# A change to a kernel

A Trainium2 kernel in Tile for eight cores. Each change is traced through the code before it is run; then its result is given, and at the end why.

## The inputs

From the reference program:

~~~python
kernel_name = 'mk_seq_preln_d1_jaxref_r4_fa48b6'
_drawn_inputs = setup_float32
def setup_float32(seed: int=0):
    np.random.seed(seed)
    _w = jnp.asarray
    def _L0_attn_setup():
        import jax, jax.numpy as jnp
        import numpy as np
        H = 16
        W = 128
        NEG = -1000000000.0
        key = jax.random.key(0)
        k1, k2 = jax.random.split(key)
        x = jax.random.normal(k1, (4, 1024, 256), dtype=jnp.float32)
        w_qkv = jax.random.normal(k2, (256, 768), dtype=jnp.float32) * 0.02
        return {'x': x, 'w_qkv': w_qkv}
    _L0_attn_in = _L0_attn_setup()
    def _L0_ffn_setup():
        import jax, jax.numpy as jnp
        import numpy as np
        ALPHA = 1.702
        LIMIT = 7.0
        K = 2
        key = jax.random.key(0)
        ks = jax.random.split(key, 4)
        B, S, H, E, I = (1, 256, 256, 8, 256)
        return {'hidden_states': jax.random.normal(ks[0], (B, S, H), jnp.float32), 'router_weight': jax.random.normal(ks[1], (E, H), jnp.float32), 'router_bias': jnp.zeros((E,), jnp.float32), 'gate_up_proj': jax.random.normal(ks[2], (E, H, 2 * I), jnp.float32) * 0.02, 'gate_up_bias': jnp.zeros((E, 2 * I), jnp.float32), 'down_proj': jax.random.normal(ks[3], (E, I, H), jnp.float32) * 0.02, 'down_bias': jnp.zeros((E, H), jnp.float32)}
    _L0_ffn_in = _L0_ffn_setup()
    _d = {'L0_attn_x': _L0_attn_in['x'], 'L0_attn_w_qkv': _L0_attn_in['w_qkv'], 'L0_ffn_router_weight': _L0_ffn_in['router_weight'], 'L0_ffn_router_bias': _L0_ffn_in['router_bias'], 'L0_ffn_gate_up_proj': _L0_ffn_in['gate_up_proj'], 'L0_ffn_gate_up_bias': _L0_ffn_in['gate_up_bias'], 'L0_ffn_down_proj': _L0_ffn_in['down_proj'], 'L0_ffn_down_bias': _L0_ffn_in['down_bias']}
    _x0 = _d['L0_attn_x']
    _d['L0_attn_x'] = jax.random.normal(jax.random.fold_in(jax.random.key(0), 1), (32, 512, 256), dtype=_x0.dtype)
    del _x0
    return _d
def setup_float32(seed=0):
    import zlib
    import numpy as np
    out = dict(_drawn_inputs(seed))
    spreads = {'L0_ffn_router_bias': (0.0, 2.0),
     'L0_ffn_gate_up_bias': (0.0, 0.439),
     'L0_ffn_down_bias': (0.0, 0.1)}
    factors = {'L0_attn_w_qkv': 2.871}
    for name, (base, spread) in spreads.items():
        noise = np.random.default_rng([zlib.crc32(name.encode()), seed]).standard_normal(out[name].shape)
        drawn = base * np.exp(spread * noise) if base else spread * noise
        out[name] = jnp.asarray(drawn.astype(out[name].dtype))
    for name, factor in factors.items():
        out[name] = (out[name] * factor).astype(out[name].dtype)
    return out
def setup_inputs():
    return {k: jnp.asarray(v).astype(jnp.bfloat16) for k, v in setup_float32(0).items()}
~~~

## The kernel

This version passes the check below. Parts that the changes do not touch are left out, as marked.

~~~python
import math
import ml_dtypes
import numpy as np
from concourse import bass, mybir
from concourse.libnrt import PhysicalAddress
from concourse.replica_groups import get_dma_mask_from_physical, logical_to_physical_core_id
BF = mybir.dt.bfloat16
FP16 = mybir.dt.float16
F32 = mybir.dt.float32
I32 = mybir.dt.int32
U32 = mybir.dt.uint32
U16 = mybir.dt.uint16
ACT = mybir.ActivationFunctionType
OP = mybir.AluOpType
AX = mybir.AxisListType
POOL = mybir.EngineType.Pool
NSEQ = 4
L = 512
NT = L // 128
D = 256
H = 16
NE = 8
BLOCKS = [[0, 1], [2, 3]]
NB = len(BLOCKS)
TS = 128
GT = 6
MAXB = max(len(b) for b in BLOCKS)
EPS = 1e-5
ALPHA = 1.702
LIMIT = 7.0
GLU_LIMIT = ALPHA * LIMIT / (1 + math.exp(-ALPHA * LIMIT))
SAFE = (1e-30, 1e20)
def input_shard_spec():
    return {}
def _consts():
# ... lines 36 to 42 left out
    groups = {
        "b": (np.float32, {
# ... lines 45 to 48 left out
            "iota": np.tile(p, (128, 1)),
            "iota8": np.tile(np.arange(8), (128, 1)),
        }),
        "h": (np.float32, {"spread": spread.reshape(128, 1024)}),
        "f": (np.float32, {
            "par": np.stack([(p // 16) % 2 == 0, (p // 16) % 2 == 1], 1),
            "iota8f": np.tile(np.arange(8), (128, 1)),
            "tstart": np.tile(np.arange(2 * MAXB * NT + NE - 1) * TS, (128, 1)),
# ... lines 57 to 68 left out
def _phys(logical):
    return PhysicalAddress.from_phys(logical_to_physical_core_id(logical))
def plain(tc, ins, out):
    nc = tc.nc
    V, PE, A = nc.vector, nc.tensor, nc.scalar
# ... lines 74 to 76 left out
        tc.psum_pool(name="fp", bufs=2) as fp,
    ):
        def const(v, name):
            src = nc.inline_tensor(np.ascontiguousarray(v).astype(ml_dtypes.bfloat16))
            t = fw.tile(list(v.shape), BF, name=name)
            nc.sync.dma_start(out=t[:], in_=src[:, :])
            return t
        ident, ones = const(np.eye(128), "f_ident"), const(np.ones((1, 128)), "f_ones")
        iota8 = const(np.tile(np.arange(8.0), (128, 1)), "f_iota8")
        wqkv = fw.tile([128, 2, 768], BF, name="f_wqkv")
        nc.sync.dma_start(out=wqkv[:], in_=ins["L0_attn_w_qkv"][:, :].rearrange("(k p) f -> p k f", p=128))
        gu = fw.tile([128, 2, NE, 512], BF, name="f_gu")
        dn = fw.tile([128, 2, NE, D], BF, name="f_dn")
# ... lines 90 to 93 left out
        gub, dnb = fw.tile([1, NE, 512], BF, name="f_gub"), fw.tile([1, NE, D], BF, name="f_dnb")
        nc.sync.dma_start(out=gub[:], in_=ins["L0_ffn_gate_up_bias"][:, :].rearrange("(o e) f -> o e f", o=1))
        nc.sync.dma_start(out=dnb[:], in_=ins["L0_ffn_down_bias"][:, :].rearrange("(o e) f -> o e f", o=1))
        rb, rw = fw.tile([1, NE], BF, name="f_rb"), fw.tile([128, D], BF, name="f_rw")
# ... lines 98 to 100 left out
        rwT = fw.tile([128, 2, NE], BF, name="f_rwT")
        pt = fp.tile([128, 2, 128], BF, name="f_pr", tag="t")
        for k in range(2):
            PE.transpose(pt[:, k], rw[:, k * 128 : (k + 1) * 128], ident[:])
        V.tensor_copy(out=rwT[:], in_=pt[:, :, 0:NE])
        def normed_T(src, name):
            st, mv = fs.tile([128, NT, 6], F32, name="f_st"), fs.tile([128, NT, 2], F32, name="f_mv")
            xh = fs.tile([128, NT, D], BF, name="f_xh")
            res = fs.tile([128, 2, L], BF, name=name)
            sd = fs.tile([128, NT, 1], F32, name="f_sd")
            for t in range(NT):
                V.bn_stats(out=st[:, t], in_=src[:, t])
                V.bn_aggr(out=mv[:, t], in_=st[:, t])
            V.tensor_scalar(out=sd[:], in0=mv[:, :, 1:2], scalar1=EPS, scalar2=None, op0=OP.add)
            A.activation(out=sd[:], in_=sd[:], func=ACT.Sqrt)
            V.reciprocal(out=sd[:], in_=sd[:])
            for t in range(NT):
                V.tensor_scalar(
                    out=xh[:, t], in0=src[:, t], scalar1=mv[:, t, 0:1], scalar2=sd[:, t], op0=OP.subtract, op1=OP.mult
                )
                pt = fp.tile([128, 2, 128], BF, name="f_pt", tag="t")
                for k in range(2):
                    PE.transpose(pt[:, k], xh[:, t, k * 128 : (k + 1) * 128], ident[:])
                V.tensor_copy(out=res[:, :, t * 128 : (t + 1) * 128], in_=pt[:])
            return res
        with tc.For_i(0, nseq, 1) as i:
            x = fs.tile([128, NT, D], BF, name="f_x")
            nc.sync.dma_start(out=x[:], in_=x_in[bass.ds(i, 1)].rearrange("o (t p) d -> p (o t) d", p=128))
            xT = normed_T(x, "f_xT")
            v = fs.tile([128, NT, D], BF, name="f_v")
            for t in range(NT):
                pv = fp.tile([128, D], F32, name="f_pv", tag="a")
                for k in range(2):
                    PE.matmul(pv[:], xT[:, k, t * 128 : (t + 1) * 128], wqkv[:, k, 512:768], start=k == 0, stop=k == 1)
                V.tensor_copy(out=v[:, t], in_=pv[:])
            x1 = fs.tile([128, NT, D], F32, name="f_x1")
            V.tensor_copy(out=x1[:], in_=x[:])
            for h in range(H):
                qk = fs.tile([16, 2, L], BF, name="f_qk")
                for o in range(2):
                    pq = fp.tile([16, L], F32, name="f_pq", tag="a")
                    for k in range(2):
                        c = o * 256 + h * 16
                        PE.matmul(pq[:], wqkv[:, k, c : c + 16], xT[:, k], start=k == 0, stop=k == 1)
                    V.tensor_copy(out=qk[:, o], in_=pq[:])
                for n in range(NT):
                    k0, k1 = max(n - 1, 0), min(n + 2, NT)
                    w = (k1 - k0) * 128
                    sc = fp.tile([128, 384], F32, name="f_sc", tag="s")
                    PE.matmul(sc[:, 0:w], qk[:, 0, n * 128 : (n + 1) * 128], qk[:, 1, k0 * 128 : k1 * 128], start=True, stop=True)
                    mx = fs.tile([128, 1], F32, name="f_mx")
                    V.reduce_max(out=mx[:], in_=sc[:, 0:w], axis=AX.X)
                    V.tensor_scalar(out=mx[:], in0=mx[:], scalar1=-0.25, scalar2=None, op0=OP.mult)
                    pe = fs.tile([128, 384], BF, name="f_pe")
                    A.activation(out=pe[:, 0:w], in_=sc[:, 0:w], func=ACT.Exp, bias=mx[:], scale=0.25)
                    sm = fs.tile([128, 1], F32, name="f_sm")
                    V.reduce_sum(out=sm[:], in_=pe[:, 0:w], axis=AX.X)
                    V.reciprocal(out=sm[:], in_=sm[:])
                    pt = fp.tile([128, 3, 128], BF, name="f_pp", tag="t")
                    pT = fs.tile([128, 3, 128], BF, name="f_pT")
                    for j in range(k1 - k0):
                        PE.transpose(pt[:, j], pe[:, j * 128 : (j + 1) * 128], ident[:])
                    V.tensor_copy(out=pT[:, 0 : k1 - k0], in_=pt[:, 0 : k1 - k0])
                    pa = fp.tile([128, 16], F32, name="f_pa", tag="a")
                    for j in range(k1 - k0):
                        PE.matmul(pa[:], pT[:, j], v[:, k0 + j, h * 16 : (h + 1) * 16], start=j == 0, stop=j == k1 - k0 - 1)
                    o = x1[:, n, h * 16 : (h + 1) * 16]
                    V.scalar_tensor_tensor(out=o, in0=pa[:], scalar=sm[:], in1=o, op0=OP.mult, op1=OP.add)
            x2T = normed_T(x1, "f_x2T")
            pw = fs.tile([128, NT, NE], F32, name="f_pw")
            for t in range(NT):
                tok = slice(t * 128, (t + 1) * 128)
                pl = fp.tile([128, NE], F32, name="f_pl", tag="a")
                for k in range(2):
                    PE.matmul(pl[:], x2T[:, k, tok], rwT[:, k], start=k == 0, stop=False)
                PE.matmul(pl[:], ones[:], rb[:], start=False, stop=True)
                lg, top = fs.tile([128, NE], F32, name="f_lg"), fs.tile([128, 8], F32, name="f_top")
                idx, idf = fs.tile([128, 8], U32, name="f_idx"), fs.tile([128, 8], F32, name="f_idf")
# ... lines 179 to 182 left out
                nm, ev = fs.tile([128, 1], F32, name="f_nm"), fs.tile([128, 8], F32, name="f_ev")
                V.tensor_scalar(out=nm[:], in0=top[:, 0:1], scalar1=-1.0, scalar2=None, op0=OP.mult)
                A.activation(out=ev[:], in_=top[:], func=ACT.Exp, bias=nm[:])
                V.reduce_sum(out=nm[:], in_=ev[:], axis=AX.X)
                V.reciprocal(out=nm[:], in_=nm[:])
                V.tensor_scalar(out=ev[:], in0=ev[:], scalar1=nm[:], scalar2=None, op0=OP.mult)
                w2 = fs.tile([128, NE], F32, name="f_w2")
# ... lines 190 to 194 left out
            for t in range(NT):
                tok = slice(t * 128, (t + 1) * 128)
                for e in range(NE):
                    pg = fp.tile([128, 512], F32, name="f_pg", tag="s")
                    for k in range(2):
                        PE.matmul(pg[:], x2T[:, k, tok], gu[:, k, e], start=k == 0, stop=False)
                    PE.matmul(pg[:], ones[:], gub[:, e], start=False, stop=True)
                    gate, sg, up = (fs.tile([128, D], F32, name=f"f_{q}") for q in ("gate", "sg", "up"))
                    ac = fs.tile([128, D], BF, name="f_ac")
                    V.tensor_scalar(out=gate[:], in0=pg[:, 0:256], scalar1=LIMIT, scalar2=None, op0=OP.min)
                    A.activation(out=sg[:], in_=gate[:], func=ACT.Sigmoid, scale=ALPHA)
                    V.tensor_tensor(out=gate[:], in0=gate[:], in1=sg[:], op=OP.mult)
                    V.tensor_scalar(out=up[:], in0=pg[:, 256:512], scalar1=-LIMIT, scalar2=LIMIT, op0=OP.max, op1=OP.min)
                    V.scalar_tensor_tensor(out=ac[:], in0=up[:], scalar=1.0, in1=gate[:], op0=OP.add, op1=OP.mult)
                    pt = fp.tile([128, 2, 128], BF, name="f_pc", tag="t")
                    acT = fs.tile([128, 2, 128], BF, name="f_acT")
                    for k in range(2):
                        PE.transpose(pt[:, k], ac[:, k * 128 : (k + 1) * 128], ident[:])
                    V.tensor_copy(out=acT[:], in_=pt[:])
                    py = fp.tile([128, D], F32, name="f_py", tag="a")
                    for k in range(2):
                        PE.matmul(py[:], acT[:, k], dn[:, k, e], start=k == 0, stop=False)
                    PE.matmul(py[:], ones[:], dnb[:, e], start=False, stop=True)
                    V.scalar_tensor_tensor(out=x1[:, t], in0=py[:], scalar=pw[:, t, e : e + 1], in1=x1[:, t], op0=OP.mult, op1=OP.add)
            ob = fs.tile([128, NT, D], BF, name="f_ob")
            V.tensor_copy(out=ob[:], in_=x1[:])
            nc.sync.dma_start(out=out[bass.ds(i, 1)].rearrange("o (t p) d -> p (o t) d", p=128), in_=ob[:])
def kernel(tc, ins, outs):
# ... lines 223 to 228 left out
    out = outs[0]
    es = ExitStack()
    with es:
        P = lambda name, bufs=1: es.enter_context(tc.sbuf_pool(name=name, bufs=bufs))
        cpool = P("consts")
        pers = P("pers")
        seqp = P("seq", 2)
        small = P("small", 4)
        moe = P("moe", 3)
        xgp = P("xgp", 4)
        ygp = P("ygp", 2)
        blk = P("blk", 1)
        ps_m = es.enter_context(tc.psum_pool(name="ps_m", bufs=3))
        ps_av = es.enter_context(tc.psum_pool(name="ps_av", bufs=1))
        es_exp, es_sc = ExitStack(), ExitStack()
        expp = es_exp.enter_context(tc.sbuf_pool(name="exp", bufs=14))
        ps_sc = es_sc.enter_context(tc.psum_pool(name="ps_sc", bufs=2))
        pid = nc.sync.partition_id()
        xs = [pers.tile([128, NT, D], BF, name=f"x{s}") for s in range(NSEQ)]
        def load_x(s):
            nc.sync.dma_start(
                out=xs[s][:],
                in_=x_in[bass.ds(pid * NSEQ + s, 1)].rearrange("o (t p) d -> p (o t) d", p=128),
            )
        load_x(0)
        cst = {}
        tables = _consts()
        def load_consts(g, dt, np_dt):
            off, table = tables[g]
            src = nc.inline_tensor(table.astype(np_dt))
            t = cpool.tile([128, table.shape[1]], dt, name=f"c_{g}")
            nc.scalar.dma_start(out=t[:], in_=src[:, :])
            for k, (o, n) in off.items():
                cst[k] = t[:, o : o + n]
        load_consts("b", BF, ml_dtypes.bfloat16)
        load_consts("f", F32, np.float32)
        wqkv = cpool.tile([128, 2, 768], BF, name="wqkv")
        nc.scalar.dma_start(out=wqkv[:], in_=w_in[:, :].rearrange("(k p) f -> p k f", p=128))
        ident, upper, ones, rowb = (cst[k] for k in ("ident", "upper", "ones", "rowb"))
        par = cst["par"]
        kz = [pers.tile([128, 2, 4, L], BF, name=f"kz{i}") for i in range(2)]
        for f in range(2):
            nc.vector.memset(kz[0][:, f], 0.0)
            nc.gpsimd.memset(kz[1][:, f], 0.0)
        mhalf = cpool.tile([128, NT, 1], F32, name="mhalf")
        nc.gpsimd.memset(mhalf[:], -0.5)
        for s in range(1, NSEQ):
            load_x(s)
        vaug = [pers.tile([128, H, 17], BF, name=f"vaug{i}") for i in range(NSEQ * NT)]
        wall = cpool.tile([128, NE, 1536], BF, name="wall")
        wgu = wall[:, :, 0:1024].rearrange("p e (k f) -> p e k f", k=2)
        wdn = wall[:, :, 1024:1536].rearrange("p e (k f) -> p e k f", k=2)
        dnb = cpool.tile([128, NE, D], BF, name="dnb")
        rwT = cpool.tile([128, 2, NE], BF, name="rwT")
        def load_router():
            rw = cpool.tile([128, D], BF, name="rw")
            nc.gpsimd.memset(rw[:], 0.0)
            nc.sync.dma_start(out=rw[0:NE], in_=rw_in[:, :])
            rlast = cpool.tile([128, 1], F32, name="rlast")
# ... lines 288 to 291 left out
            pt = ps_m.tile([128, 2, 128], BF, name="pt_rw", tag="m")
# ... lines 293 to 295 left out
        def load_experts():
# ... lines 297 to 301 left out
            gub = cpool.tile([NE, 512], BF, name="gub")
            nc.sync.dma_start(out=gub[:], in_=gub_in[:, :])
            nc.gpsimd.tensor_scalar(out=gub[:, 256:512], in0=gub[:, 256:512], scalar1=1.0, scalar2=None, op0=OP.add)
            for h in range(2):
                wlast = ygp.tile([128, 4, 512], BF, name="wlast", tag="yg")
# ... lines 307 to 321 left out
        x2T = [pers.tile([128, len(q) * L, 2], BF, name=f"x2T{b}") for b, q in enumerate(BLOCKS)]
        recs = pers.tile([128, NSEQ * NT, H], F32, name="recs")
        top = [
            [blk.tile([128, len(q) * NT, 8], dt, name=f"top{b}{n}") for n, dt in (("v", F32), ("i", U32))]
# ... lines 326 to 328 left out
        stage = [nc.dram_tensor(f"stage{s}", [128, 7, NT, D], BF)[:, :, :, :] for s in range(3)]
        stage += [pers.tile([128, 7, NT, D], BF, name=f"stage{s}") for s in range(3, NSEQ)]
        flag = pers.tile([128, 1], F32, name="flag")
        flags = pers.tile([128, 7, 1], F32, name="flags")
        NROW = NSEQ * NT * H
        nc.gpsimd.memset(flags[:], float(NROW))
        V = nc.vector
        last = {}
        def behind(inst, other):
            tc.add_manual_dep(
                inst, other.name,
                mybir.DependencyInfo(mybir.DependencyClass.NoSync, mybir.DependencyReason.DATA), reason="order",
            )
        def ordered(one):
            if "dve" in last:
                behind(one.ins, last["dve"])
            return one
        def layernorm(src, dst, by, split):
            st = small.tile([128, NT, 6], F32, name="st")
            mv = small.tile([128, NT, 2], F32, name="mv")
            rs = small.tile([128, NT, 1], F32, name="rs")
            ve = small.tile([128, NT, 1], F32, name="ve")
            for t in range(NT):
                ordered(V.bn_stats(out=st[:, t], in_=src[:, t]))
                V.bn_aggr(out=mv[:, t], in_=st[:, t])
            for ts in [slice(0, NT - 1), slice(NT - 1, NT)] if split else [slice(0, NT)]:
                V.tensor_scalar(out=ve[:, ts], in0=mv[:, ts, 1:2], scalar1=EPS, scalar2=None, op0=OP.add)
                last["pow"] = nc.gpsimd.tensor_tensor(out=rs[:, ts], in0=ve[:, ts], in1=mhalf[:, ts], op=OP.pow).ins
            yield 2
            for t in range(NT):
                one = by.tensor_scalar(
                    out=dst[:, t], in0=src[:, t], scalar1=mv[:, t, 0:1], scalar2=rs[:, t], op0=OP.subtract, op1=OP.mult
                )
                if by is V:
                    ordered(one)
            last.setdefault("dve", one.ins)
        pre = {}
        def pre_attn(s):
            xh = seqp.tile([128, NT, D], BF, name="xh")
            yield from layernorm(xs[s], xh, nc.gpsimd if s == 1 else V, False)
            yield 2
            pt = ps_m.tile([128, 2, L], BF, name="pt", tag="m")
            for k in range(2):
                for t in range(NT):
                    nc.tensor.transpose(pt[:, k, t * 128 : (t + 1) * 128], xh[:, t, k * 128 : (k + 1) * 128], ident)
                if k == 0:
                    yield 1
            xT = seqp.tile([128, 2, L], BF, name="xT")
            nc.vector.tensor_copy(out=xT[:], in_=pt[:])
            yield 2
            kT = seqp.tile([128, 2, L], BF, name="kT")
            qe = seqp.tile([128, 2, 2, L], BF, name="qe")
            pre[s] = (kz[s % 2], qe)
            for f in range(2):
                pk = ps_m.tile([128, L], F32, name="pk", tag="m")
                for k in range(2):
                    nc.tensor.matmul(pk[:], wqkv[:, k, 256 + f * 128 : 256 + (f + 1) * 128], xT[:, k], start=k == 0, stop=k == 1)
                nc.vector.tensor_copy(out=kT[:, f], in_=pk[:])
                for j in range(4):
                    rows = slice(32 * j, 32 * j + 32)
                    if s == 0:
                        nc.vector.tensor_copy(out=kz[0][rows, f, j], in_=kT[rows, f])
                    else:
                        nc.sync.dma_start(out=kz[s % 2][rows, f, j], in_=kT[rows, f])
                yield 1
                pq = ps_m.tile([128, L], F32, name="pq", tag="m")
                for k in range(2):
                    nc.tensor.matmul(pq[:], wqkv[:, k, f * 128 : (f + 1) * 128], xT[:, k], start=k == 0, stop=k == 1)
                for r in range(2):
                    if s == 0:
                        nc.scalar.activation(out=qe[:, f, r], in_=pq[:], func=ACT.Copy, scale=par[:, r : r + 1])
                    else:
                        nc.vector.tensor_scalar(
                            out=qe[:, f, r], in0=pq[:], scalar1=par[:, r : r + 1], scalar2=None, op0=OP.mult
                        )
                yield 1
            for t in range(NT):
                nc.gpsimd.memset(vaug[s * NT + t][:, :, 16:17], 1.0)
                pv = ps_m.tile([128, D], F32, name="pv", tag="m")
                for k in range(2):
                    nc.tensor.matmul(pv[:], xT[:, k, t * 128 : (t + 1) * 128], wqkv[:, k, 512:768], start=k == 0, stop=k == 1)
                nc.vector.tensor_copy(
                    out=vaug[s * NT + t][:, :, 0:16], in_=pv[:].rearrange("p (h e) -> p h e", h=H)
                )
                yield 1
        def q_range(kb):
            return max(kb - 1, 0), min(kb + 2, NT)
        ex, pa, todo = {}, {}, []
        def av(s, n, f, r):
            if (f, r) == (0, 0):
                pa[n] = ps_av.tile([128, H, 17], F32, name="pa")
            kbs = [kb for kb in range(NT) if abs(kb - n) <= 1]
            for j in range(4):
                h = f * 8 + 2 * j + r
                for i, kb in enumerate(kbs):
                    c = (n - q_range(kb)[0]) * 128
                    nc.tensor.matmul(
                        pa[n][:, h, :], ex[s, kb, f, r][:, j, c : c + 128], vaug[s * NT + kb][:, h, :],
                        start=i == 0, stop=i == len(kbs) - 1,
                    )
            if (f, r) == (1, 1):
                g = s * NT + n
                nc.vector.reciprocal(out=recs[:, g, :], in_=pa[n][:, :, 16])
                at = small.tile([128, H, 16], BF, name="at")
                nc.vector.tensor_tensor(
                    out=at[:], in0=pa[n][:, :, 0:16], in1=recs[:, g, :].unsqueeze(2).to_broadcast([128, H, 16]), op=OP.mult
                )
                last["dve"] = nc.vector.tensor_tensor(
                    out=x1[s][:, n], in0=xs[s][:, n], in1=at[:].rearrange("p h e -> p (h e)"), op=OP.add
                ).ins
        def av_next():
            if todo:
                av(*todo.pop(0))
        def attn(s):
            kz, qe = pre.pop(s)
            for kb in range(NT):
                a, b = q_range(kb)
                n = (b - a) * 128
                g = 4 if n == 256 else 2
                for f in range(2):
                    for r in range(2):
                        et = expp.tile([128, 4, 384], BF, name="et")
                        ex[s, kb, f, r] = et
                        for j0 in range(0, 4, g):
                            sc = ps_sc.tile([128, g, 1024 // g], F32, name="sc")
                            for j in range(j0, j0 + g):
                                nc.tensor.matmul(
                                    sc[:, j - j0, 0:n], kz[:, f, j, kb * 128 : (kb + 1) * 128],
                                    qe[:, f, r, a * 128 : b * 128], start=True, stop=True,
                                )
                            nc.scalar.activation(
                                out=et[:, j0 : j0 + g, 0:n], in_=sc[:, :, 0:n], func=ACT.Exp, scale=0.25
                            )
                            if j0 == 0:
                                av_next()
                        todo.extend((s, m, f, r) for m in ([kb - 1] if kb else []))
                        yield
            todo.extend((s, NT - 1, f, r) for f in range(2) for r in range(2))
        def post(s):
            b, sb = next((b, q.index(s)) for b, q in enumerate(BLOCKS) if s in q)
            xh = seqp.tile([128, NT, D], BF, name="xh")
            yield from layernorm(x1[s], xh, V, True)
            nc.gpsimd.memset(xh[:, :, 255:256], 1.0)
            yield 3 if s < NSEQ - 1 else 2
            pt = ps_m.tile([128, 2, L], BF, name="pt", tag="m")
            for k in range(2):
                for t in range(NT):
                    nc.tensor.transpose(pt[:, k, t * 128 : (t + 1) * 128], xh[:, t, k * 128 : (k + 1) * 128], ident)
                if k == 0:
                    yield 1
            to, src = x2T[b][:, sb * L : (sb + 1) * L, :], pt[:].rearrange("p k t -> p t k")
            if s == NSEQ - 1:
                nc.scalar.activation(out=to, in_=src, func=ACT.Copy)
            else:
                V.tensor_copy(out=to, in_=src)
            yield 2
            pl = ps_m.tile([128, NT, NE], F32, name="pl", tag="m")
            for t in range(NT):
                for k in range(2):
                    o = sb * L + t * 128
                    nc.tensor.matmul(pl[:, t, :], x2T[b][:, o : o + 128, k], rwT[:, k, :], start=k == 0, stop=k == 1)
            lg = small.tile([128, NT, NE], F32, name="lg")
            nc.vector.tensor_copy(out=lg[:], in_=pl[:])
            for t in range(NT):
                g = sb * NT + t
                V.max(out=top[b][0][:, g], in_=lg[:, t])
                V.max_index(out=top[b][1][:, g], in_max=top[b][0][:, g], in_values=lg[:, t])
            if s == BLOCKS[b][-1]:
                yield from route(b)
        def sizes(b):
            ntb = len(BLOCKS[b]) * NT
            ntiles = 2 * ntb * 128 // TS + NE - 1
            return ntb, ntiles, -(-ntiles // GT) * GT
        def route(b):
            NTB, NTILES, NTILES_G = sizes(b)
            TB = NTB * 128
            vals, idx = top[b]
            ev = blk.tile([128, NTB, 8], F32, name=f"ev{b}")
            V.tensor_tensor(out=ev[:], in0=vals[:], in1=vals[:, :, 0:1].to_broadcast([128, NTB, 8]), op=OP.subtract)
            nc.scalar.activation(out=ev[:], in_=ev[:], func=ACT.Tanh, scale=0.5)
            den = blk.tile([128, NTB, 8], F32, name=f"den{b}")
            V.tensor_scalar(out=den[:], in0=ev[:], scalar1=-1.0, scalar2=1.0, op0=OP.mult, op1=OP.add)
            V.reciprocal(out=den[:], in_=den[:])
            V.scalar_tensor_tensor(out=ev[:], in0=ev[:], scalar=1.0, in1=den[:], op0=OP.add, op1=OP.mult)
            sm = blk.tile([128, NTB], F32, name=f"sm{b}")
            V.reduce_sum(out=sm[:], in_=ev[:], axis=AX.X)
            V.reciprocal(out=sm[:], in_=sm[:])
            pw = blk.tile([128, 2, NTB], F32, name=f"pw{b}")
            V.scalar_tensor_tensor(
                out=pw[:].rearrange("p k t -> p t k"), in0=ev[:, :, 0:2], scalar=1 / ALPHA,
                in1=sm[:].unsqueeze(2).to_broadcast([128, NTB, 2]), op0=OP.mult, op1=OP.mult,
            )
            m12 = blk.tile([128, 2, NTB, NE], F32, name=f"m12{b}")
# ... lines 522 to 526 left out
            mm = blk.tile([128, NTB, NE], BF, name=f"mm{b}")
            V.tensor_tensor(out=mm[:], in0=m12[:, 0], in1=m12[:, 1], op=OP.add)
            yield 3
            pr = ps_m.tile([128, NTB + 1, NE], F32, name="pr", tag="m")
# ... lines 531 to 536 left out
            ci = blk.tile([128, NE], I32, name=f"ci{b}")
# ... lines 538 to 540 left out
            cf = blk.tile([128, NE], F32, name=f"cf{b}")
            V.tensor_copy(out=cf[:], in_=ci[:])
            end = blk.tile([128, NE], F32, name=f"end{b}")
            zero8 = blk.tile([128, NE], F32, name=f"zero8{b}")
            nc.gpsimd.memset(zero8[:], 0.0)
            V.tensor_tensor_scan(out=end[:], data0=cf[:], data1=zero8[:], initial=0.0, op0=OP.add, op1=OP.add)
            beg = blk.tile([128, NE], F32, name=f"beg{b}")
            V.tensor_tensor(out=beg[:], in0=end[:], in1=cf[:], op=OP.subtract)
            rk = blk.tile([128, NTB, NE], F32, name=f"rk{b}")
            V.tensor_tensor(out=rk[:], in0=pr[:, 0:NTB, :], in1=beg[:].unsqueeze(1).to_broadcast([128, NTB, NE]), op=OP.add)
            sl = blk.tile([128, 2, NTB, NE], F32, name=f"sl{b}")
            for k in range(2):
                V.tensor_tensor(out=sl[:, k], in0=m12[:, k], in1=rk[:], op=OP.mult)
            slot = blk.tile([128, 2 * NTB], F32, name=f"slot{b}")
            V.reduce_sum(out=slot[:], in_=sl[:].rearrange("p k t e -> p (k t) e"), axis=AX.X)
            cmp = blk.tile([1, NTILES, NE], F32, name=f"cmp{b}")
# ... lines 557 to 560 left out
            te = blk.tile([1, NTILES], F32, name=f"te{b}")
            V.reduce_sum(out=te[:], in_=cmp[:], axis=AX.X)
            tei = blk.tile([1, NTILES], I32, name=f"tei{b}")
            V.tensor_scalar(out=tei[:], in0=te[:], scalar1=float(NE - 1), scalar2=None, op0=OP.min)
            sloti = blk.tile([128, 2 * NTB], I32, name=f"sloti{b}")
            V.tensor_copy(out=sloti[:], in_=slot[:])
            rt = blk.tile([128, 2, 2 * NTB], I32, name=f"rt{b}")
            V.tensor_scalar(out=rt[:, 0], in0=sloti[:], scalar1=TS - 1, scalar2=None, op0=OP.bitwise_and)
            V.tensor_scalar(out=rt[:, 1], in0=sloti[:], scalar1=sh, scalar2=None, op0=OP.arith_shift_right)
            rtf = blk.tile([128, 2, 2 * NTB], BF, name=f"rtf{b}")
            V.tensor_copy(out=rtf[:], in_=rt[:])
            ohr = blk.tile([128, 2 * NTB, TS], FP16, name="ohr")
# ... lines 573 to 577 left out
            oht = blk.tile([128, 2 * NTB, NTILES_G], FP16, name="oht")
# ... lines 579 to 582 left out
            rhs = blk.tile([128, 2 * NTB, 2, NTILES_G], FP16, name="rhs")
# ... lines 584 to 593 left out
            pi = ps_m.tile([128, 2, NTILES_G], F32, name="pi", tag="m")
            for q in range(2 * NTB):
                nc.tensor.matmul(pi[:], ohr[:, q], rhs[:, q], start=q == 0, stop=q == 2 * NTB - 1)
            tv = blk.tile([128, 2, NTILES_G], F32, name=f"tv{b}")
            V.tensor_copy(out=tv[:], in_=pi[:])
            v, pslot = tv[:, 0], tv[:, 1]
            ta = blk.tile([128, NTILES_G], F32, name=f"ta{b}")
            V.scalar_tensor_tensor(out=ta[:], in0=v, scalar=-1.0, in1=v, op0=OP.mult, op1=OP.max)
            tok = blk.tile([128, NTILES_G], F32, name=f"tok{b}")
            V.tensor_scalar(out=tok[:], in0=ta[:], scalar1=-1.0, scalar2=0.0, op0=OP.add, op1=OP.max)
            tokh = blk.tile([128, NTILES_G], FP16, name=f"tokh{b}")
            V.tensor_scalar(out=tokh[:], in0=tok[:], scalar1=float(TB - 1), scalar2=None, op0=OP.min)
            yield 2
            pgi = ps_m.tile([128, 8, NTILES_G], F32, name="pgi", tag="m")
            for c in range(8):
                nc.tensor.matmul(pgi[:, c], cst["spread"][:, c * 128 : (c + 1) * 128], tokh[:], start=True, stop=True)
            gi = blk.tile([128, NTILES_G * TS // 16], U16, name=f"gi{b}")
            V.tensor_copy(out=gi[:].rearrange("p (t c) -> p c t", c=8), in_=pgi[:])
            second = blk.tile([128, NTILES_G], F32, name=f"second{b}")
            V.tensor_scalar(out=second[:], in0=v, scalar1=0.0, scalar2=float(TB), op0=OP.is_lt, op1=OP.mult)
            none = blk.tile([128, NTILES_G], F32, name=f"none{b}")
            V.tensor_scalar(out=none[:], in0=v, scalar1=0.0, scalar2=float(4 * TB), op0=OP.is_equal, op1=OP.mult)
            V.scalar_tensor_tensor(out=ta[:], in0=ta[:], scalar=-1.0, in1=second[:], op0=OP.add, op1=OP.add)
            dest = blk.tile([128, NTILES_G], I32, name=f"dest{b}")
# ... lines 618 to 622 left out
        def gather(b, g):
            gi = routed[b][3]
            xg[b, g] = xgp.tile([128, GT * TS], U32, name="xg")
            nc.gpsimd.indirect_copy(
                out=xg[b, g][:], data=x2T[b][:].rearrange("p t k -> p (t k)").bitcast(U32),
                idxs=gi[:, g * GT * TS // 16 : (g + 1) * GT * TS // 16], i_know_this_is_slow=True,
            )
        def experts(b):
            NTB, NTILES, NTILES_G = sizes(b)
            TB = NTB * 128
            tei, dest, pslot, _ = routed[b]
            ydram[b] = nc.dram_tensor(f"y_rows{b}", [2 * TB, D], BF)
# ... lines 635 to 637 left out
            def gate_up(j):
                g, gj = divmod(j, GT)
                if (gj == 0 and (b, g) not in xg) or (gj == 1 and (g + 1) * GT < NTILES):
                    gather(b, g if gj == 0 else g + 1)
                xv = xg[b, g][:].bitcast(BF).rearrange("p (t k) -> p t k", k=2)
                e = nc.values_load(
                    tei[0:1, j : j + 1], engines={mybir.EngineType.PE}, min_val=0, max_val=NE - 1,
                    skip_runtime_bounds_check_because="a count of experts, clamped to NE - 1",
                )
                pg = psum["pg"].tile([128, 512], F32, name="pg")
                for k in range(2):
                    nc.tensor.matmul(
                        pg[:], xv[:, gj * TS : (gj + 1) * TS, k], wflat[:, bass.ds(e * 1536 + k * 512, 512)],
                        start=k == 0, stop=k == 1,
                    )
                gate, up = pg[:, 0:256], pg[:, 256:512]
                th = moe.tile([128, D], BF, name="th", bufs=5)
                nc.scalar.activation(out=th[:], in_=gate, func=ACT.Silu, scale=ALPHA)
                uc = moe.tile([128, D], BF, name="uc", bufs=5)
                V.tensor_scalar(out=uc[:], in0=up, scalar1=1.0 - LIMIT, scalar2=1.0 + LIMIT, op0=OP.max, op1=OP.min)
                ac = moe.tile([128, 2, 128], BF, name="ac", bufs=5)
                last["ac"] = last["dve"] = V.scalar_tensor_tensor(
                    out=ac[:].rearrange("p c t -> p (c t)"), in0=th[:], scalar=GLU_LIMIT, in1=uc[:], op0=OP.min, op1=OP.mult
                ).ins
                return e, ac
            def transpose(e, ac):
                pt = ps_m.tile([128, 2, 128], BF, name="pt_ac", tag="m")
                for k in range(2):
                    nc.tensor.transpose(pt[:, k], ac[:, k], ident)
                act = moe.tile([128, 2, 128], BF, name="act")
                nc.scalar.activation(out=act[:], in_=pt[:], func=ACT.Copy)
                return e, act
            def down(j, e, act):
                py = ps_m.tile([128, D], F32, name="py", tag="m")
                nc.tensor.matmul(py[:], rowb, bflat[:, bass.ds(e * 256, 256)], start=True, stop=False)
                for k in range(2):
                    nc.tensor.matmul(
                        py[:], act[:, k], wflat[:, bass.ds(e * 1536 + (1024 + k * 256), 256)], start=False, stop=k == 1
                    )
                y = late[0].tile([128, D], BF, name="y")
                nc.scalar.activation(out=y[:], in_=py[:], func=ACT.Copy, scale=pslot[:, j : j + 1])
                sc = nc.gpsimd.indirect_dma_start(
                    out=yd[:, :], out_offset=bass.IndirectOffsetOnAxis(ap=dest[:].bitcast(U32)[:, j : j + 1], axis=0),
                    in_=y[:], in_offset=None, bounds_check=2 * TB - 1, oob_is_err=False,
                )
                for one in scat:
                    tc.declare_no_dep(sc.ins, one, reason="rows are distinct")
                scat.append(sc.ins)
            gu, tr = {}, {}
            for j in range(NTILES + 3):
# ... lines 688 to 691 left out
                if 0 <= j - 3:
                    down(j - 3, *tr.pop(j - 3))
                yield
        def combine(b):
            src = ydram[b][:, :].rearrange("(k t p) d -> p k t d", k=2, p=128)
            for sb, s in enumerate(BLOCKS[b]):
                yg = ygp.tile([128, 2, NT, D], BF, name="yg", tag="yg")
                for k in range(2):
                    ld = (nc.scalar if b == NB - 1 else nc.sync).dma_start(out=yg[:, k], in_=src[:, k, sb * NT : (sb + 1) * NT])
                    for one in scatters[b]:
                        tc.add_manual_dep(
# ... lines 703 to 708 left out
        with tc.collective(replica_groups=[list(range(8))], shared_outs=[t[:] for t in stage] + [flags[:]], sems=NSEQ + 1) as cc:
            def check_rows():
                cl = blk.tile([128, NSEQ * NT, H], F32, name="cl")
                first = V.tensor_scalar(out=cl[:], in0=recs[:], scalar1=SAFE[0], scalar2=SAFE[1], op0=OP.max, op1=OP.min)
                behind(first.ins, last["ac"])
                V.tensor_tensor(out=cl[:], in0=cl[:], in1=recs[:], op=OP.is_equal)
                V.reduce_sum(out=flag[:], in_=cl[:].rearrange("p g h -> p (g h)"), axis=AX.X)
            def unsafe_rows():
                low = small.tile([128, 1], F32, name="low")
                red = V.tensor_reduce(out=low[:], in_=flags[:, :, 0], axis=AX.X, op=OP.min)
                behind(red.ins, last["ac"])
                V.tensor_tensor(out=low[:], in0=low[:], in1=flag[:], op=OP.min)
                bad = small.tile([128, 1], BF, name="bad")
                V.tensor_scalar(out=bad[:], in0=low[:], scalar1=NROW - 0.5, scalar2=None, op0=OP.is_lt)
                pb = ps_m.tile([1, 1], F32, name="pb", tag="m")
                nc.tensor.matmul(pb[:], bad[:], ones[:, 0:1], start=True, stop=True)
                badi = blk.tile([1, 1], I32, name="badi")
                V.tensor_copy(out=badi[:], in_=pb[:])
                return nc.values_load(badi[0:1, 0:1], min_val=0, max_val=128)
# ... lines 728 to 745 left out
            def collect(b):
                for arm in tc.SwitchCoreId([POOL], n=128):
                    r = arm.logical % 8
                    base = arm.logical - r
                    if r == 0:
# ... lines 751 to 755 left out
                        if b == 0:
                            cc.wait_inc(cc.sems[NSEQ], n, acquire=[flags[:]])
                for s in BLOCKS[b]:
                    for q in (1, 2, 3, 4, 5, 6, 7, 0):
                        nc.sync.dma_start(
                            out=out[NSEQ * q + s].rearrange("(t p) d -> p t d", p=128),
                            in_=stage[s][:, q - 1] if q else obuf[s][:], cond=(pid == 0), cond_hint=True,
                        )
            def run(gen):
                for _ in gen:
                    pass
            step, waiting = [0], []
            def later(gen, start, urgent=False):
                waiting.append([step[0] + start, gen, urgent])
            def tick():
                for one in [w for w in waiting if w[0] <= step[0]]:
                    with tc.high_priority() if one[2] else ExitStack():
                        delay = next(one[1], None)
                    if delay is None:
                        waiting.remove(one)
                    else:
                        one[0] = step[0] + delay
                step[0] += 1
            in_order = lambda: tc.manual_schedule(engines={mybir.EngineType.PE})
            psum = {}
            with in_order():
                first = pre_attn(0)
                with tc.high_priority():
                    for _ in range(6):
                        next(first)
                for s in range(NSEQ):
                    if s + 1 < NSEQ:
                        later(pre_attn(s + 1), 0)
                    if s:
                        later(post(s - 1), 5)
                    for i, _ in enumerate(attn(s)):
# ... lines 792 to 796 left out
                            later(load_router(), 0)
                        if (s, i) == (1, 4):
                            load_experts()
                        tick()
                es_sc.close()
                psum["pg"] = es.enter_context(tc.psum_pool(name="ps_pg", bufs=4))
                e0 = experts(0)
                for _ in range(2):
                    next(e0)
                    av_next()
                    av_next()
                while todo:
                    av_next()
                es_exp.close()
                late.append(es.enter_context(tc.sbuf_pool(name="late", bufs=16)))
                later(post(NSEQ - 1), 0, True)
                tick()
                for _ in e0:
# ... lines 815 to 834 left out
~~~

## The check

Each version is built for the chip and then run in the instruction-level simulator with its race detector on. The run must end, and the outputs must be finite and agree with the reference within bounds. A version can fail by a data race, a semaphore race, a deadlock, NaN or inf, wrong values, a read of memory that it has not written, or a refusal by the build. The simulator fills memory that was never written with NaN and refuses most reads of bytes that still belong to an earlier tile. Tile gives a tile its slot at its first write; tiles of one tag take their slots in the order in which the code first writes them, while other ready work may be reordered; a deadlock over slots is found when the kernel is built.

## Change 1, to the kernel above

~~~diff
--- before.py
+++ after.py
@@ -141,7 +141,7 @@
                     pq = fp.tile([16, L], F32, name="f_pq", tag="a")
                     for k in range(2):
                         c = o * 256 + h * 16
-                        PE.matmul(pq[:], wqkv[:, k, c : c + 16], xT[:, k], start=k == 0, stop=k == 1)
+                        PE.matmul(pq[:, :], wqkv[:, k, c : c + 16], xT[:, k], start=k == 0, stop=k == 1)
                     V.tensor_copy(out=qk[:, o], in_=pq[:])
                 for n in range(NT):
                     k0, k1 = max(n - 1, 0), min(n + 2, NT)
@@ -238,11 +238,11 @@
         xgp = P("xgp", 4)
         ygp = P("ygp", 2)
         blk = P("blk", 1)
-        ps_m = es.enter_context(tc.psum_pool(name="ps_m", bufs=3))
+        ps_m = es.enter_context(tc.psum_pool(name="ps_m", bufs=1))
         ps_av = es.enter_context(tc.psum_pool(name="ps_av", bufs=1))
         es_exp, es_sc = ExitStack(), ExitStack()
         expp = es_exp.enter_context(tc.sbuf_pool(name="exp", bufs=14))
-        ps_sc = es_sc.enter_context(tc.psum_pool(name="ps_sc", bufs=2))
+        ps_sc = es_sc.enter_context(tc.psum_pool(name="ps_sc", bufs=3))
         pid = nc.sync.partition_id()
         xs = [pers.tile([128, NT, D], BF, name=f"x{s}") for s in range(NSEQ)]
         def load_x(s):
@@ -363,6 +363,8 @@
                     ordered(one)
             last.setdefault("dve", one.ins)
         pre = {}
+        def half(name, s):
+            return ps_m.tile([128, L], F32, name=name, tag="m") if s else ps_sc.tile([128, 2, L], F32, name=name, tag="sc")[:, 0]
         def pre_attn(s):
             xh = seqp.tile([128, NT, D], BF, name="xh")
             yield from layernorm(xs[s], xh, nc.gpsimd if s == 1 else V, False)
@@ -380,10 +382,10 @@
             qe = seqp.tile([128, 2, 2, L], BF, name="qe")
             pre[s] = (kz[s % 2], qe)
             for f in range(2):
-                pk = ps_m.tile([128, L], F32, name="pk", tag="m")
-                for k in range(2):
-                    nc.tensor.matmul(pk[:], wqkv[:, k, 256 + f * 128 : 256 + (f + 1) * 128], xT[:, k], start=k == 0, stop=k == 1)
-                nc.vector.tensor_copy(out=kT[:, f], in_=pk[:])
+                pk = half("pk", s)
+                for k in range(2):
+                    nc.tensor.matmul(pk[:, :], wqkv[:, k, 256 + f * 128 : 256 + (f + 1) * 128], xT[:, k], start=k == 0, stop=k == 1)
+                nc.vector.tensor_copy(out=kT[:, f], in_=pk[:, :])
                 for j in range(4):
                     rows = slice(32 * j, 32 * j + 32)
                     if s == 0:
@@ -391,15 +393,15 @@
                     else:
                         nc.sync.dma_start(out=kz[s % 2][rows, f, j], in_=kT[rows, f])
                 yield 1
-                pq = ps_m.tile([128, L], F32, name="pq", tag="m")
-                for k in range(2):
-                    nc.tensor.matmul(pq[:], wqkv[:, k, f * 128 : (f + 1) * 128], xT[:, k], start=k == 0, stop=k == 1)
+                pq = half("pq", s)
+                for k in range(2):
+                    nc.tensor.matmul(pq[:, :], wqkv[:, k, f * 128 : (f + 1) * 128], xT[:, k], start=k == 0, stop=k == 1)
                 for r in range(2):
                     if s == 0:
-                        nc.scalar.activation(out=qe[:, f, r], in_=pq[:], func=ACT.Copy, scale=par[:, r : r + 1])
+                        nc.scalar.activation(out=qe[:, f, r], in_=pq[:, :], func=ACT.Copy, scale=par[:, r : r + 1])
                     else:
                         nc.vector.tensor_scalar(
-                            out=qe[:, f, r], in0=pq[:], scalar1=par[:, r : r + 1], scalar2=None, op0=OP.mult
+                            out=qe[:, f, r], in0=pq[:, :], scalar1=par[:, r : r + 1], scalar2=None, op0=OP.mult
                         )
                 yield 1
             for t in range(NT):
@@ -450,7 +452,7 @@
                         et = expp.tile([128, 4, 384], BF, name="et")
                         ex[s, kb, f, r] = et
                         for j0 in range(0, 4, g):
-                            sc = ps_sc.tile([128, g, 1024 // g], F32, name="sc")
+                            sc = ps_sc.tile([128, g, 1024 // g], F32, name="sc", tag="sc")
                             for j in range(j0, j0 + g):
                                 nc.tensor.matmul(
                                     sc[:, j - j0, 0:n], kz[:, f, j, kb * 128 : (kb + 1) * 128],
@@ -661,14 +663,14 @@
                 ).ins
                 return e, ac
             def transpose(e, ac):
-                pt = ps_m.tile([128, 2, 128], BF, name="pt_ac", tag="m")
+                pt = psum["t"].tile([128, 2, 128], BF, name="pt_ac", tag="t")
                 for k in range(2):
                     nc.tensor.transpose(pt[:, k], ac[:, k], ident)
                 act = moe.tile([128, 2, 128], BF, name="act")
                 nc.scalar.activation(out=act[:], in_=pt[:], func=ACT.Copy)
                 return e, act
             def down(j, e, act):
-                py = ps_m.tile([128, D], F32, name="py", tag="m")
+                py = psum["t"].tile([128, D], F32, name="py", tag="t")
                 nc.tensor.matmul(py[:], rowb, bflat[:, bass.ds(e * 256, 256)], start=True, stop=False)
                 for k in range(2):
                     nc.tensor.matmul(
@@ -800,6 +802,7 @@
                         tick()
                 es_sc.close()
                 psum["pg"] = es.enter_context(tc.psum_pool(name="ps_pg", bufs=4))
+                psum["t"] = es.enter_context(tc.psum_pool(name="ps_t", bufs=2))
                 e0 = experts(0)
                 for _ in range(2):
                     next(e0)
~~~

### Trace

1. The hunks, in order.
 - `plain`, `pq[:]` becomes `pq[:, :]`: the same [16, 512] F32 access, tag "a" of pool `fp`.
 - `ps_m` goes from 3 bufs to 1, and `ps_sc` from 2 to 3. Both are PSUM pools; tags "m" and "sc".
 - New helper `half(name, s)`: an "m" tile [128, 512] F32 for s > 0, and for s = 0 the slice `[:, 0]` of an "sc" tile [128, 2, 512] F32.
 - `pre_attn`: `pk` and `pq` come from `half`, indexed `[:, :]`.
 - `attn`: `sc` names its tag "sc".
 - `transpose` and `down`: `pt_ac` and `py` move from "m" to tag "t" of `psum["t"]`.
 - After `es_sc.close()`: new pool `ps_t`, 2 bufs, beside `ps_pg` with 4.

2. PSUM space in the attention phase. The largest "m" tile is `pt` [128, 2, 512] BF = 2048 bytes, one bank. `pa` is 16·17·4 = 1088 bytes, one bank after padding. An `sc` tile is 1024 F32 = 4096 bytes, two banks. Before: 3 + 1 + 2·2 = 8. After: 1 + 1 + 3·2 = 8. There are 8 banks of 2 KiB per partition, so it fits.

3. PSUM space in the expert phase. `ps_sc` is closed, which frees 6 banks. `ps_pg` holds [128, 512] F32, one bank each, 4 in all; `ps_t` holds 512 bytes (`pt_ac`) or 1024 bytes (`py`), padded to one bank, 2 in all. 1 + 1 + 4 + 2 = 8. In `route`, NTILES = 2·8·128/128 + 7 = 23 and NTILES_G = 24, so `pgi` is 8·24·4 = 768 bytes: one bank. No refusal for space on these lines.

4. Is `psum["t"]` set before its first use? `transpose` runs only inside the `experts` generator; `e0 = experts(0)` is created after `psum["t"] = ...`, and its first `next(e0)` comes later still. The key exists.

5. Does the s = 0 slice make legal operands? `ps_sc.tile([128, 2, L], ...)[:, 0]` is [128, 512], one whole bank, and `pk[:, :]` indexes it like a tile. One matmul writes 512 F32 columns, exactly a bank. The second bank of that slot is neither written nor read. For g = 4, `sc` puts two 256-column heads in a bank; each is a single matmul with `start=True, stop=True`, so no open group can lose its bits. Legal.

6. Now the one "m" slot. Which code holds an "m" tile across a `yield`? In `pre_attn` and in `post`: `pt = ps_m.tile([128, 2, L], ...)`, four transposes for k = 0, `if k == 0: yield 1`, four transposes for k = 1, then the copy that reads `pt`. Between the two halves `pt` is written but cannot be released, because its remaining writers and its reader have not been issued. Can another generator ask for an "m" tile in that gap?

7. Steps of `pre_attn(s+1)`, started by `later(..., 0)` at relative tick 0 of sequence s (16 ticks: 4 kb · 2 f · 2 r).
 - 0: statistics, `yield 2`.
 - 2: normalise, `yield 2`.
 - 4: `pt`, k = 0, `yield 1`.
 - 5: k = 1, `xT` copy, `yield 2`.
 - 7: `pk` f0. 8: `pq` f0. 9: `pk` f1. 10: `pq` f1.
 - 11 to 14: `pv` for t = 0 to 3.

8. Steps of `post(s-1)`, started by `later(..., 5)`.
 - 5: statistics, `yield 2`.
 - 7: normalise, memset, `yield 3` (s-1 < 3).
 - 10: `pt`, k = 0, `yield 1`.
 - 11: k = 1, copy to `x2T`, `yield 2`.
 - 13: `pl`.

9. Check the `pre_attn` gap first, ticks 4 to 5: at tick 4 `post` has not started, and at tick 5 it does only statistics, after `pre_attn` in the list. That gap is clean as far as these two generators go. `load_router` and lines 792-796 are left out, so the remaining steps of `first` and the router's `pt_rw` cannot be placed.

10. The `post` gap, ticks 10 to 11, for s = 1 (`pre_attn(2)` with `post(0)`). `later(pre_attn(s + 1), 0)` is appended before `later(post(s - 1), 5)`, and `tick` walks `waiting` in list order.
 - Tick 10: `pre_attn(2)` issues `pq` f1 (s = 2, so an "m" tile); then `post(0)` issues the k = 0 transposes into its `pt`, an "m" tile.
 - Tick 11: `pre_attn(2)` goes first and issues `pv = ps_m.tile([128, D], F32, name="pv", tag="m")` with its matmuls; only then does `post(0)` issue the k = 1 transposes and the copy.

11. PE order is thus: `pt` k = 0, `pv` matmuls, `pt` k = 1. With one slot, `pv`'s first write needs `pt` released. The release needs the `V.tensor_copy(out=to, in_=src)`, which needs the k = 1 transposes. Those stand behind `pv` on the PE.

12. May the scheduler lift the k = 1 transposes over `pv`? The loop runs under `in_order()`, which is `tc.manual_schedule(engines={mybir.EngineType.PE})`, so PE keeps the order written; `post(0)` is not urgent either. The cycle is `pv` → release of `pt` → copy → k = 1 → `pv`.

13. Does something else break the cycle? With the old 3 bufs, `pv` took another slot, which is why that interleaving ran before. The change moved only `pk`/`pq` of sequence 0 and the expert tiles out of "m"; `pv`, and `pk`/`pq` for s ≥ 1, still share it. The same collision recurs at s = 2, `pre_attn(3)` with `post(1)`.

14. Remaining place: `transpose`/`down` alternate on two "t" slots, each tile allocated, filled and read inside one call, so no gap of the kind in step 6 opens there.

15. Weighing. Space, shapes and names hold. The fault met first, and forced by the fixed PE order, is the wait over the single "m" slot at tick 11 of sequence 1, when the build allocates slots. An unseen line among 792-796 could shift ticks, but the printed `tick()` per trip gives this collision. The forecast is a deadlock found at the build.

Verdict before the run: it deadlocks (chance of passing: 6 in 100).

### Result

The version deadlocked.

~~~text
concourse.bass_interp.DeadlockException: Deadlock detected!
Tile pv_951 (needed by I-952, InstMatmult from kernel.py::411) is waiting for a slot of tag 'm' of pool 'ps_m' (bufs=1); all of that tag's slots are held by pt_924.
If the tiles on a line above must be live at the same time, raise bufs= for their tag or give some of them another tag.
Core 0, ins I-953, InstMatmult from kernel.py::411 deadlocked waiting for instruction I-952, InstMatmult from kernel.py::411 to start in instruction I-953
Core 0, ins I-954, InstTensorCopy from kernel.py::412 deadlocked waiting for instruction I-953, InstMatmult from kernel.py::411 to complete in instruction I-954
Core 0, ins I-955, InstMatmult from kernel.py::478 deadlocked waiting for instruction I-953, InstMatmult from kernel.py::411 to start in instruction I-955
Core 0, ins I-956, InstMatmult from kernel.py::478 deadlocked waiting for instruction I-955, InstMatmult from kernel.py::478 to start in instruction I-956
Core 0, ins I-957, InstMatmult from kernel.py::478 deadlocked waiting for instruction I-956, InstMatmult from kernel.py::478 to start in instruction I-957
Core 0, ins I-959, InstTensorCopy from kernel.py::485 deadlocked waiting for instruction I-956, InstMatmult from kernels/t
~~~

## Trying a fix

Steps 10 to 12 found this: the message's `pt_924` is the tile `post(0)` holds over its `yield 1`; `pv_951` (I-952, line 411) wants the only "m" slot, and line 478's transposes queue behind it. The same gap in `pre_attn` is closed too; the printed message is cut.

~~~diff
--- before.py
+++ after.py
@@ -370,10 +370,9 @@
             yield from layernorm(xs[s], xh, nc.gpsimd if s == 1 else V, False)
             yield 2
+            yield 1
             pt = ps_m.tile([128, 2, L], BF, name="pt", tag="m")
             for k in range(2):
                 for t in range(NT):
                     nc.tensor.transpose(pt[:, k, t * 128 : (t + 1) * 128], xh[:, t, k * 128 : (k + 1) * 128], ident)
-                if k == 0:
-                    yield 1
             xT = seqp.tile([128, 2, L], BF, name="xT")
             nc.vector.tensor_copy(out=xT[:], in_=pt[:])
@@ -473,10 +472,9 @@
             nc.gpsimd.memset(xh[:, :, 255:256], 1.0)
             yield 3 if s < NSEQ - 1 else 2
+            yield 1
             pt = ps_m.tile([128, 2, L], BF, name="pt", tag="m")
             for k in range(2):
                 for t in range(NT):
                     nc.tensor.transpose(pt[:, k, t * 128 : (t + 1) * 128], xh[:, t, k * 128 : (k + 1) * 128], ident)
-                if k == 0:
-                    yield 1
             to, src = x2T[b][:, sb * L : (sb + 1) * L, :], pt[:].rearrange("p k t -> p t k")
             if s == NSEQ - 1:
~~~

Both `pt` tiles are now allocated, filled and copied out within one step, so no other "m" tile falls between. Each generator keeps its number of yields and its total delay, so later steps stay on their ticks and the 6 calls of `next(first)` reach the same place. PSUM stays at 8 banks in both phases. The remaining risk is an "m" tile held over a yield in left-out lines, likeliest around `pr` in `route`. Chance of passing: 85 in 100.

The patched version passed the check.

The run confirms that the build and the check pass with one "m" slot, so no left-out line, including those around `pr` in `route`, brings another deadlock; it was not run on a chip. The patch cures the fault. It gives up spreading the eight transposes of `post`'s `pt`, and of `pre_attn`'s for s > 0, over two ticks, with another generator's matmuls between. The `pre_attn` hunks were not tested alone, so nothing shows that they were needed. No further printed place needs mending.

## Why change 1 failed

The deciding rule is that a slot stays held until all accesses of its tile are done, while an engine under `tc.manual_schedule` keeps the order written. With one slot, no tile of the tag may therefore wait for work that stands behind the next tile's first write on that engine. The first half comes from Tile's release mechanism and the message, the second from `in_order()` over PE. In the passing kernel `bufs=3` gave `pv` another slot, so `post` could keep its `pt` across the `yield`.

On a chip. The build stops while the instructions are being ordered, so no program exists and nothing reaches a chip.

The trace in hindsight. The forecast of the trace was right, and steps 10 to 12 decided it. The result settles step 12's reading of `manual_schedule`: the k = 1 transposes were not lifted over `pv`.

Step 9 left open lines 792-796 and `load_router`; the pass of the patched version shows that they bring no deadlock with one "m" slot. Step 13's repeat at s = 2 was never met as a fault of its own, since the build stopped in sequence 1 and the patched version closes that gap as well.

To carry over. When a tag shared by interleaved generators loses slots, list each tile of that tag held across a `yield` and run the ticks, in `waiting` order. Look for a gap in which the held tiles fill every slot and another tile of the tag is first written on an engine whose order is fixed, ahead of work there that a held tile's release needs.
